# A change to a kernel

A Trainium2 kernel in raw Bass. Each change is traced through the code before it is run; then its result is given, and at the end why.

## The inputs

The reference program's inputs, by name, type and shape:

~~~text
x: float32 [16, 256, 128]
ctx_1024: float32 [16, 1601, 128]
L0_attn_Wqk: float32 [128, 256]
L0_attn_bqk: float32 [256]
L0_attn_Wv: float32 [128, 128]
L0_attn_bv: float32 [128]
L0_attn_Wn: float32 [128, 16]
L0_attn_bn: float32 [16]
L0_attn_Wo: float32 [128, 128]
L0_attn_bo: float32 [128]
L0_xattn_Wq: float32 [128, 128]
L0_xattn_Wk: float32 [128, 128]
L0_xattn_Wv: float32 [128, 128]
L0_xattn_Wo: float32 [128, 128]
L0_ffn_wqkv: float32 [2, 128, 1536]
L0_ffn_q_scale: float32 [2, 64]
L0_ffn_k_scale: float32 [2, 64]
L0_ffn_wo: float32 [2, 512, 128]
L0_ffn_ln_g: float32 [2, 128]
L0_ffn_ln_b: float32 [2, 128]
L0_ffn_w1: float32 [2, 128, 682]
L0_ffn_b1: float32 [2, 682]
L0_ffn_w2: float32 [2, 341, 128]
L0_ffn_b2: float32 [2, 128]
~~~

## The kernel

This version passes the check below. Parts that the changes do not touch are left out, as marked.

~~~python
from contextlib import ExitStack
import concourse.bass as bass
from concourse import mybir
from concourse.bass import ds
F32 = mybir.dt.float32
BF16 = mybir.dt.bfloat16
I32 = mybir.dt.int32
ALU = mybir.AluOpType
ACT = mybir.ActivationFunctionType
AX = mybir.AxisListType
P = 128
B, S, D = 16, 256, 128
# ... lines 13 to 19 left out
CTX = 1601
ST = (CTX + P - 1) // P
CTXP = ST * P
KCH = CTXP // HG
VCH = [(0, 4), (4, 7), (7, 10), (10, 13)]
CH = 512
NCH = T // CH
FH, FD = 8, 64
# ... lines 28 to 33 left out
def aligned_loop(nc, eng, times):
    return nc.Fori(0, times, engines=bass.OrderedEngineSet([eng.engine]), head_slot={eng.engine: 0})
def shift_in(sp, shifted, zT, landed, n):
    sp.dma_start(shifted[n % 4][0:64, :], zT[0:64, n * S:(n + 1) * S]).then_inc(landed[n % 4], 16)
    sp.dma_start(shifted[n % 4][64:P, 1:S], zT[64:P, n * S:(n + 1) * S - 1]).then_inc(landed[n % 4], 16)
def layer_norm(nc, tag, norms, src, dst, loads=(), zeros=(), gain=None, source=None,
# ... lines 40 to 44 left out
    with ExitStack() as ctx:
        sb = lambda name, shape, dt: ctx.enter_context(nc.sbuf_tensor(f"{tag}_{name}", shape, dt))
        ps = lambda name, shape: ctx.enter_context(nc.psum_tensor(f"{tag}_{name}", shape, F32))
        sem = lambda name: ctx.enter_context(nc.semaphore(f"{tag}_{name}"))
        square = [sb(f"square{n}", [P, CH], F32) for n in range(NCH)]
        rstd = [sb(f"rstd{g}", [P, CH], F32) for g in range(NG)]
        rsquare = [sb(f"rsquare{g}", [P, CH], F32) for g in range(NG)]
        mean = [ps(f"mean{u}", [P, CH]) for u in range(2)]
        var = [ps(f"var{g}", [P, CH]) for g in range(NG)]
        wide = [ps(f"wide{u}", [P, CH]) for u in range(4)]
        means = mean if project is not None else [*mean, wide[0], wide[1]]
        MB = len(means)
        at = [slice(n * CH, (n + 1) * CH) for n in range(NCH)]
# ... lines 58 to 61 left out
        if loads or source is not None:
            @block.sync
            def _(sp):
                if source is not None:
                    for n in range(NCH):
                        sp.dma_start(src[:, at[n]], source[:, at[n]]).then_inc(arrived[n], 16)
                for tile, dram in loads:
                    sp.dma_start(tile, dram).then_inc(landed, 16)
                if next_shift is not None:
                    shifted, batches_landed = next_shift
                    sp.wait_ge(cleared, len(zeros))
                    for n in range(4):
                        sp.wait_ge(normed, base + n // 2 + 1)
                        shift_in(sp, shifted, dst, batches_landed, n)
                if loads:
                    sp.wait_ge(landed, 16 * len(loads))
# ... lines 78 to 84 left out
        def _(pe):
# ... lines 86 to 114 left out
            def keep_warm(times):
                for _ in range(times):
# ... lines 117 to 184 left out
def retention(nc, zT, w, vb):
    CK = 64
    NB = 3
    with ExitStack() as ctx:
        sb = lambda name, shape, dt=F32: ctx.enter_context(nc.sbuf_tensor(f"r_{name}", shape, dt))
        ps = lambda name, shape: ctx.enter_context(nc.psum_tensor(f"r_{name}", shape, F32))
        sem = lambda name: ctx.enter_context(nc.semaphore(f"r_{name}"))
# ... lines 192 to 202 left out
        even = ps("even", [P, CH])
        odd = ps("odd", [P, CH])
# ... lines 205 to 222 left out
        def _(pe):
            def project(n, u):
# ... lines 225 to 229 left out
                pe.matmul(psk, w["wk"][:, :], staged[u][:, :], start=True, stop=True).then_inc(k_projected, 1)
# ... lines 231 to 296 left out
                for m in range(HL):
                    act.activation(qm[u][:, m, :], q32[u][:, :], ACT.Copy,
                                   scale=w["rowmask"][:, m:m + 1]).then_inc(qm_ready, 1)
            def take_out(n):
                act.wait_ge(mixed, n + 1)
                to = zT[:, ds(n * S, S)].rearrange("p (t e q) -> p t e q", e=2, q=CK)
                for e in range(2):
                    act.activation(to[:, :, e, :], pso[e].rearrange("p (t q) -> p t q", q=CK), ACT.Copy).then_inc(o_ready, 1)
            act.mul(nbn[:, :], w["bn"][:, :], -1.0).then_inc(neg_bn, 1)
            act.wait_ge(neg_bn, 1)
            def turn(n, u):
                keys(n + 2, (u + 2) % NB)
                inverse(n + 2, (u + 2) % NB)
                take_out(n)
                split_queries(n + 2, (u + 2) % NB)
            for n in range(2):
                keys(n, n)
                inverse(n, n)
                split_queries(n, n)
            turns(act, turn)
        @block.vector
        def _(dve):
            def tokens(n, u):
                dve.wait_ge(kv_projected, n + 1)
                dve.tensor_tensor(kv[u][:, :, :], pskv[:, :, :],
                                  w["bkv"][:, :].unsqueeze(1).broadcast_to([P, 2, 2 * D]), ALU.add).then_inc(kv_ready, 1)
            def queries(n, u):
                dve.wait_ge(n_exp, n + 1)
                dve.scalar_tensor_tensor(q32[u][:, :], psnq[:, 1, :], w["bq"][:, 0:1], inv_n[u][:, :],
                                         ALU.add, ALU.mult).then_inc(q_ready, 1)
            def mask(n, g):
                if g == 0:
                    dve.wait_ge(scored, n + 1)
                rows = lambda x: x[:, :, :, :].rearrange("p t m q -> p (t m) q")
                dve.tensor_tensor(rows(pm[g]), rows(sc[g]), w["causal"][:, :].unsqueeze(1).broadcast_to([P, 2 * HL, CK]),
                                  ALU.mult).then_inc(masked, 1)
            def keep_states(n):
                dve.wait_ge(summed, n + 1)
                dve.tensor_tensor(state[:, :, :], pss, w["same_head"][:, :].unsqueeze(1).broadcast_to([P, 3, D]),
                                  ALU.mult).then_inc(state_ready, 1)
            def turn(n, u):
                mask(n, 0)
                keep_states(n)
                for g in range(1, HG):
                    mask(n, g)
                tokens(n + 2, (u + 2) % NB)
                queries(n + 2, (u + 2) % NB)
            for n in range(2):
                queries(n, n)
                tokens(n, n)
            turns(dve, turn)
        @block.gpsimd
        def _(pool):
            def stage(n, u):
                if past(n, NB):
                    pool.wait_ge(kv_projected, n - NB + 1)
                from_batch = min(n, B - 1) if isinstance(n, int) else n
                pool.tensor_copy(staged[u][:, :], zT[:, ds(from_batch * S, S)]).then_inc(z_staged, 1)
            def turn(n, u):
                pool.wait_ge(kv_ready, n + 1)
                if past(n, NB):
                    pool.wait_ge(mixed, n - NB + 1)
                if past(n, 1):
                    pool.wait_ge(beaten, n)
                pool.tensor_tensor(pool_beat[:, :], w["bq"][:, :], w["bk"][:, :], ALU.add).then_inc(beaten, 1)
                for m in range(HL):
                    pool.tensor_copy(vb[u][:, :, :, m, HD * m:HD * (m + 1)],
                                     kv[u][:, :, D:2 * D].rearrange("p t (g m d) -> p t g m d", g=HG, m=HL)[:, :, :, m, :]
                                     ).then_inc(v_set, 1)
                if not isinstance(n, int) or n + 3 < B + 2:
                    stage(n + 3, u)
            for n in range(3):
                stage(n, n)
            for n in range(NB):
                turn(n, n)
            with aligned_loop(nc, pool, 3) as i:
                for u in range(NB):
                    turn(NB * i + NB + u, u)
            for n in range(4 * NB, B):
                turn(n, n % NB)
# ... lines 377 to 390 stand in the diff
        sem = lambda name: ctx.enter_context(nc.semaphore(f"x_{name}"))
        cT, v, kx, qx = tiles["cT"], tiles["v"], tiles["kx"], tiles["qx"]
        kp, krest = sb("kp", [P, PARTS, CTXP], BF16), sb("krest", [P, KCUT])
        qp, qrest = sb("qp", [P, PARTS, S], BF16), sb("qrest", [P, P])
        vnext = sb("vnext", [P, ST, D])
        probs = [[sb(f"probs{s}{y}", [P, 2, 2, S]) for y in range(2)] for s in range(4)]
        oT, zq = sb("oT", [P, S]), sb("zq", [P, S])
        pss = [ps(f"pss{b}", [P, 2, 2, S]) for b in range(3)]
        acc = ps("acc", [P, CH])
        psp = ps("psp", [P, CH])
        c_landed = [sem(f"c_landed{u}") for u in range(2)]
        stacked = [sem(f"stacked{u}") for u in range(2)]
        first_projected, first_hi, first_rest = sem("first_projected"), sem("first_hi"), sem("first_rest")
        first_mid, first_lo = sem("first_mid"), sem("first_lo")
        projected, freed = sem("projected"), sem("freed")
        k_cut, q_cut, v_set, z_copied = sem("k_cut"), sem("q_cut"), sem("v_set"), sem("z_copied")
        scored, weighed, mixed, o_ready = sem("scored"), sem("weighed"), sem("mixed"), sem("o_ready")
        block = ctx.enter_context(nc.Block())
        FIRST = [(pss[2][:, 0, 0, :], [qp[:, b, :] for b in range(PARTS)], probs[0][1], S)] + [
            (pss[c // 2][:, c % 2, :, :].rearrange("p e l -> p (e l)")[:, 0:KCH],
             [kp[:, b, c * KCH:(c + 1) * KCH] for b in range(PARTS)], probs[c][0], KCH) for c in range(HG)]
        def rest_of(i):
            _, _, tile, size = FIRST[i]
            return tile[:, :, :, :].rearrange("p y e l -> p (y e l)")[:, 0:size]
        def uses_before(n):
            return V0 if isinstance(n, int) and n == 0 else V0 - 2 + (OUT_AT + 2) * n
        def piece_use(n, kind, c):
            return uses_before(n) + PIECES.index((kind, c))
        def out_use(n, c):
            if isinstance(n, int) and n >= B - 2:
                return uses_before(B - 1) + 2 * (n - (B - 2)) + c
            return uses_before(n + 1) + OUT_AT + c
        def bank(k, h):
            return (k + h) % 3
        def turns(eng, body):
            for n in range(B):
                body(n, n % 2, n // 2, n % 3, last=n == B - 1)
        @block.sync
        def _(sp):
            def load(m, par):
                sp.dma_start(cT[par][:, :], context[m, :, :]).then_inc(c_landed[par], 16)
            def stack_queries(par):
                for b in range(PARTS):
                    sp.dma_start(qx[par][b:P:4, :, :],
                                 qp[:, :, :].rearrange("p a l -> p (a l)")).then_inc(stacked[par], 16)
            def stack_keys(par, half):
                at = slice(half * HALF, (half + 1) * HALF)
                for b in range(PARTS):
                    sp.dma_start(kx[par][b:P:4, :, at], kp[:, b, at]).then_inc(stacked[par], 16)
            def turn(n, par):
                sp.wait_ge(scored, n * PAIRS + 1)
# ... lines 442 to 448 stand in the diff
                    load(n + 3, 1 - par)
            load(1, 1)
            sp.wait_ge(first_lo, 1)
            stack_queries(0)
            for half in range(2):
                sp.wait_ge(first_lo, 3 + 2 * half)
                stack_keys(0, half)
            sp.wait_ge(projected, V0)
            load(2, 0)
            for n in range(B - 1):
                turn(n, n % 2)
            sp.wait_ge(stacked[1], B // 2 * PACKED)
        @block.tensor
        def _(pe):
# ... lines 463 to 474 stand in the diff
                                        cT[0][:, j * P:(j + 1) * P], w["wv"][:, :], start=True, stop=True)
                    ins.then_inc(projected, 1)
            def project_queries(n, c):
                if c == 0:
                    pe.wait_ge(z_copied, n + 1)
                begin(piece_use(n, "q", c))
                for r in range(HL):
                    ins = pe.matmul(psp[32 * r:32 * r + 32, 0:P], w["wq"][:, 32 * r:32 * r + 32],
                                    zq[:, c * P:(c + 1) * P], start=True, stop=True)
                ins.then_inc(projected, 1)
            def project_keys(n, par, half, c):
                if c == 0:
                    pe.wait_ge(c_landed[par], (half + 1) * 16)
                begin(piece_use(n, "k", c))
                for r in range(HL):
                    ins = pe.matmul(psp[32 * r:32 * r + 32, 0:KCUT], w["wk"][:, 32 * r:32 * r + 32],
                                    cT[par][:, c * KCUT:(c + 1) * KCUT], start=True, stop=True)
                ins.then_inc(projected, 1)
            def project_values(n, par, j):
                begin(piece_use(n, "v", j))
                for r in range(HL):
                    ins = pe.matmul(psp[32 * r:32 * r + 32, 0:D], cT[par][:, j * P + 32 * r:j * P + 32 * r + 32],
                                    w["wv"][:, :], start=True, stop=True)
                ins.then_inc(projected, 1)
            def project_out(n, c):
                begin(out_use(n, c))
                for r in range(HL):
                    ins = pe.matmul(psp[32 * r:32 * r + 32, 0:P], w["wo"][:, 32 * r:32 * r + 32],
                                    oT[:, c * P:(c + 1) * P], start=True, stop=True)
                ins.then_inc(projected, 1)
            def score(n, par, half, k, p):
                if p == 0:
                    pe.wait_ge(stacked[par], (half + 1) * PACKED)
                if not (isinstance(n, int) and n == 0 and p < 1):
                    pe.wait_ge(weighed, n * UNITS + 2 * p - 1)
                for e in range(2):
                    g, j = divmod(2 * p + e, ST)
                    for a in range(PARTS):
                        for r in range(HL):
                            rows = slice(32 * r, 32 * r + 32)
                            ins = pe.matmul(pss[bank(k, 2 * p + r // 2)][:, r % 2, e, :], kx[par][rows, g, j * P:(j + 1) * P],
                                            qx[par][rows, g, a * S:(a + 1) * S], start=(a == 0), stop=(a == PARTS - 1))
                ins.then_inc(scored, 1)
            def mix(n, p):
                if p == 0 and not (isinstance(n, int) and n == 0):
                    pe.wait_ge(o_ready, n)
                pe.wait_ge(weighed, n * UNITS + 2 * p + 2)
                for e in range(2):
                    u = 2 * p + e
                    g, j = divmod(u, ST)
                    if j == 0:
                        pe.wait_ge(v_set, n * HG + g + 1)
                    for r in range(HL):
                        ins = pe.matmul(acc[32 * r:32 * r + 32, 0:S], v[:, j, g, r, :],
                                        probs[SLOT[p]][r // 2][:, r % 2, e, :], start=(u == 0), stop=(u == UNITS - 1))
                ins.then_inc(mixed, 1)
            def turn(n, par, half, k, last=False):
                first = isinstance(n, int) and n == 0
                for p in range(PAIRS):
                    if p + 1 < PAIRS:
                        score(n, par, half, k, p + 1)
                    elif not last:
                        score(n + 1, 1 - par, half + par, k + 1, 0)
                    if p < OUT_AT and not last:
                        kind, c = PIECES[p]
                        if kind == "q":
                            project_queries(n, c)
                        elif kind == "k":
                            project_keys(n, 1 - par, half, c)
                        else:
                            project_values(n, 1 - par, c)
                    if OUT_AT <= p < OUT_AT + 2 and not first:
                        project_out(n - 1, p - OUT_AT)
                    if p > 0:
                        mix(n, p - 1)
# ... lines 550 to 555 stand in the diff
            pe.wait_ge(o_ready, B)
            for c in range(2):
                project_out(B - 1, c)
        @block.gpsimd
        def _(pool):
            def turn(n, par, half, k, last=False):
                if not last:
                    if not (isinstance(n, int) and n == 0):
                        pool.wait_ge(z_copied, n)
                        pool.wait_ge(projected, uses_before(n))
                    pool.tensor_copy(zq[:, :], zT[:, ds((n + 1) * S, S)]).then_inc(z_copied, 1)
            turns(pool, turn)
        @block.scalar
        def _(act):
            def first_part(i):
                act.wait_ge(first_projected, i + 1)
                act.activation(FIRST[i][1][0], FIRST[i][0], ACT.Copy).then_inc(first_hi, 1)
            def second_part(i):
                act.wait_ge(first_rest, i + 1)
                act.activation(FIRST[i][1][1], rest_of(i), ACT.Copy).then_inc(first_mid, 1)
            def turn(n, par, half, k, last=False):
                first = isinstance(n, int) and n == 0
                for p in range(PAIRS):
                    before = max((q for q in range(p) if SLOT[q] == SLOT[p]), default=None)
                    if before is None:
                        before = max(q for q in range(PAIRS) if SLOT[q] == SLOT[p]) - PAIRS
                    act.wait_ge(scored, n * PAIRS + p + 1)
                    if not (first and before < 0):
                        act.wait_ge(mixed, n * PAIRS + before + 1)
                    for y in range(2):
                        act.activation(probs[SLOT[p]][y][:, :, :, :], pss[bank(k, 2 * p + y)][:, :, :, :], ACT.Sigmoid,
                                       scale=HD ** -0.5).then_inc(weighed, 1)
            first_part(0)
            for i in range(1, len(FIRST)):
                first_part(i)
                second_part(i - 1)
            second_part(len(FIRST) - 1)
            turns(act, turn)
        @block.vector
        def _(dve):
            def rest_part(i):
                dve.wait_ge(first_hi, i + 1)
                dve.tensor_tensor(rest_of(i), FIRST[i][0], FIRST[i][1][0], ALU.subtract).then_inc(first_rest, 1)
            def last_part(i):
                dve.wait_ge(first_mid, i + 1)
                dve.tensor_tensor(FIRST[i][1][2], rest_of(i), FIRST[i][1][1], ALU.subtract).then_inc(first_lo, 1)
            def cut_keys(n, c):
                at = slice(c * KCUT, (c + 1) * KCUT)
                use, done = piece_use(n, "k", c), (n * KN + c) * 3
                dve.wait_ge(projected, use + 1)
                dve.tensor_copy(kp[:, 0, at], psp[:, 0:KCUT]).then_inc(k_cut, 1)
                dve.wait_ge(k_cut, done + 1)
                dve.tensor_tensor(krest[:, :], psp[:, 0:KCUT], kp[:, 0, at], ALU.subtract).then_inc(freed, 1)
                dve.wait_ge(freed, use + 1)
                dve.tensor_copy(kp[:, 1, at], krest[:, :]).then_inc(k_cut, 1)
                dve.wait_ge(k_cut, done + 2)
                dve.tensor_tensor(kp[:, 2, at], krest[:, :], kp[:, 1, at], ALU.subtract).then_inc(k_cut, 1)
            def cut_queries(n, c):
                at = slice(c * P, (c + 1) * P)
                use, done = piece_use(n, "q", c), (n * 2 + c) * 3
                dve.wait_ge(projected, use + 1)
                dve.tensor_copy(qp[:, 0, at], psp[:, 0:P]).then_inc(q_cut, 1)
                dve.wait_ge(q_cut, done + 1)
                dve.tensor_tensor(qrest[:, :], psp[:, 0:P], qp[:, 0, at], ALU.subtract).then_inc(freed, 1)
                dve.wait_ge(freed, use + 1)
                dve.tensor_copy(qp[:, 1, at], qrest[:, :]).then_inc(q_cut, 1)
                dve.wait_ge(q_cut, done + 2)
                dve.tensor_tensor(qp[:, 2, at], qrest[:, :], qp[:, 1, at], ALU.subtract).then_inc(q_cut, 1)
            def copy_values(use, a, b):
                dve.wait_ge(projected, use + 1)
                dve.tensor_copy(vnext[:, a:b, :],
                                psp[:, 0:(b - a) * P].rearrange("p (t n) -> p t n", n=P)).then_inc(freed, 1)
            def set_values(n, g, copied):
                dve.wait_ge(freed, copied)
                if not (isinstance(n, int) and n == 0):
                    dve.wait_ge(mixed, (n - 1) * PAIRS + ((g + 1) * ST + 1) // 2)
                lo = g * HL * HD
                dve.tensor_copy(v[:, :, g, :, HD * g:HD * (g + 1)],
                                vnext[:, :, lo:lo + HL * HD].rearrange("p j (h d) -> p j h d", h=HL)).then_inc(v_set, 1)
            def take_out(n):
                dve.wait_ge(mixed, (n + 1) * PAIRS)
                dve.tensor_copy(oT[:, :], acc[:, 0:S]).then_inc(o_ready, 1)
            def add(n, c):
                dve.wait_ge(projected, out_use(n, c) + 1)
                at = ds(n * S + c * P, P)
                dve.tensor_tensor(xT[:, at], psp[:, 0:P], xT[:, at], ALU.add).then_inc(freed, 1)
            def turn(n, par, half, k, last=False):
                first = isinstance(n, int) and n == 0
                if not last:
                    dve.wait_ge(stacked[par], (half + 1) * PACKED)
                    cut_queries(n, 0)
                if not first:
                    take_out(n - 1)
                if not last:
                    cut_queries(n, 1)
                if not first:
                    set_values(n, HG - 1, uses_before(n))
                if not last:
                    for c in range(KN):
                        cut_keys(n, c)
                    for j in range(ST):
                        copy_values(piece_use(n, "v", j), j, j + 1)
                    for g in range(HG - 1):
                        set_values(n + 1, g, piece_use(n, "v", ST - 1) + 1)
                if not first:
                    for c in range(2):
                        add(n - 1, c)
            rest_part(0)
            for i in range(1, len(FIRST)):
                rest_part(i)
                last_part(i - 1)
            last_part(len(FIRST) - 1)
            for c in range(V0):
                copy_values(c, *VCH[c])
            for g in range(HG):
                set_values(0, g, V0)
            turns(dve, turn)
            take_out(B - 1)
            for c in range(2):
                add(B - 1, c)
def local_and_gate(nc, tag, norms, gates, zT, w, staged, hs, moved, landed, layer, xT=None, out=None, stored=None):
    KEYS = [[(0, P, 0, P)], [(WINDOW, WINDOW + P, 0, WINDOW), (P, S, WINDOW, P)]]
    HALF = FH // 2
    QK = 2 * FH
    PH = FH // 2
    ones_mean, eps, pick, run = norms["ones_mean"], norms["eps"], norms["pick"], norms["runs"]
    norms["runs"] += 1
    base, NG = run * NCH, NCH // 4
    mean_ready, centered, square_ready, var_ready, log_ready, guess_ready, refined, spread, scaled_out = norms["sems"]
    folded, bias_ready, up, gelu_ready, gate_ready, down, gate_added = gates
    runs, passes = layer * NCH, layer * NCH * HC
    LAST = (B - 1, (B - 1) % 4, (B - 1) // 4)
    with ExitStack() as ctx:
        sb = lambda name, shape, dt=F32: ctx.enter_context(nc.sbuf_tensor(f"{tag}_{name}", shape, dt))
        ps = lambda name, shape: ctx.enter_context(nc.psum_tensor(f"{tag}_{name}", shape, F32))
        sem = lambda name: ctx.enter_context(nc.semaphore(f"{tag}_{name}"))
        tabA, tabB = sb("tabA", [P, 2, 2, FD]), sb("tabB", [P, 2, 2, FD])
        square = sb("square", [P, QK, FD])
        direct = [[sb(f"direct{u}{t}", [P, QK, FD]) for t in range(2)] for u in range(2)]
        raw = [sb(f"raw{t}", [P, QK, FD]) for t in range(2)]
        turned_half = [sb(f"turned_half{t}", [P, QK, FD]) for t in range(2)]
        sumsq, inv_norm = sb("sumsq", [P, 2, QK]), [sb(f"inv_norm{u}", [P, 2, QK]) for u in range(2)]
        root, tmp_a, tmp_b = sb("root", [P, 2, QK]), sb("tmp_a", [P, 2, QK]), sb("tmp_b", [P, 2, QK])
        qT = [sb(f"qT{u}", [P, PH, S]) for u in range(2)]
        kT = [sb(f"kT{u}", [P, PH, S]) for u in range(2)]
        vt = [sb(f"vt{u}", [P, 2, INNER]) for u in range(2)]
        vmid = [sb(f"vmid{u}", [P, INNER]) for u in range(2)]
        neg_sim = [sb(f"neg_sim{b}", [P, FH, P]) for b in range(2)]
        prob = [sb(f"prob{b}", [P, FH, P]) for b in range(2)]
        probT = [sb(f"probT{b}", [P, FH, P]) for b in range(2)]
        neg_top = [sb(f"neg_top{b}", [P, FH]) for b in range(2)]
        total, inv_total = [sb(f"total{b}", [P, FH]) for b in range(2)], [sb(f"inv_total{b}", [P, FH]) for b in range(2)]
        oT = sb("oT", [P, PH, S])
        beat = sb("beat", [P, 1])
        psq, psk = ps("psq", [P, FH, FD]), ps("psk", [P, FH, FD])
        psvy = ps("psvy", [P, CH])
        pss = [ps(f"pss{e}", [P, PH, P]) for e in range(2)]
        pst = [ps(f"pst{h}", [P, HALF, P]) for h in range(2)]
        pso = ps("pso", [P, PH, P])
        bias = sb("bias", [P, 2 * HC])
        flat = lambda tile: tile[:, :, :].rearrange("p a b -> p (a b)")
        halves = lambda tile: [flat(tile)[:, 0:CH], flat(tile)[:, CH:2 * CH]]
        squared_chunk = [x for u in range(2) for t in range(2) for x in halves(direct[u][t])]
        rstd, rsquare = halves(raw[0]), halves(raw[1])
        gelu = [*halves(turned_half[0]), halves(turned_half[1])[0]]
        gated = [[*halves(neg_sim[0]), halves(prob[0])[0]], [*halves(neg_sim[1]), halves(prob[1])[0]]]
        means = [flat(psk), flat(psq)]
        var = [flat(pss[0]), flat(pss[1])]
        wide = [[flat(pst[0]), flat(pst[1]), flat(pso), flat(psk)], [flat(psq), flat(pss[1]), flat(psq), flat(pss[1])]]
        psg, psa, psy = [flat(pss[0]), flat(pst[0]), flat(pso)], [psvy[:, :], flat(pst[1]), flat(psk)], flat(psq)
        at = [slice(n * CH, (n + 1) * CH) for n in range(NCH)]
        summed_out = sem("summed_out") if out is not None else None
        ready = sem("ready")
        q_projected, k_projected, squared = sem("q_projected"), sem("k_projected"), sem("squared")
        raw_q, raw_k, straight_q, straight_k = sem("raw_q"), sem("raw_k"), sem("straight_q"), sem("straight_k")
        first_cleared = sem("first_cleared")
        summed, halved, joined = sem("summed"), sem("halved"), sem("joined")
        newton, rooted, scaled = sem("newton"), sem("rooted"), [sem(f"scaled{t}") for t in range(2)]
        flipped_q, flipped_k, placed_q, placed_k = sem("flipped_q"), sem("flipped_k"), sem("placed_q"), sem("placed_k")
        v_projected, v_ready = sem("v_projected"), sem("v_ready")
        mid_landed = [sem(f"mid_landed{u}") for u in range(2)]
        scored, masked, exped = sem("scored"), sem("masked"), sem("exped")
        inverted, normed, turned, copied = sem("inverted"), sem("normed"), sem("turned"), sem("copied")
        valued, o_ready, out_ready, added = sem("valued"), sem("o_ready"), sem("out_ready"), sem("added")
        block = ctx.enter_context(nc.Block())
        def exists(x):
            return not isinstance(x[0], int) or 0 <= x[0] < B
        def at_least(eng, sem, value):
            if not isinstance(value, int) or value > 0:
                eng.wait_ge(sem, value)
        def later(x, by):
            n, r, q = x
            return n + by, (r + by) % 4, q + (r + by) // 4
        def turns(eng, body, per):
            for n in range(-2, 2):
                body((n, n % 4, n // 4))
            with aligned_loop(nc, eng, (B - 4) // per) as i:
# ... lines 753 to 766 left out
        def _(sp):
            def shift(n):
                sp.wait_ge(v_projected, 2 * n - 6)
                shift_in(sp, staged, zT, landed, n)
            def middle(n):
                sp.wait_ge(v_ready, 2 * n + 2)
                if n >= 2:
                    sp.wait_ge(valued, 2 * n - 2)
                sp.dma_start(vmid[n % 2][0:64, :], vt[n % 2][64:P, 0, :]).then_inc(mid_landed[n % 2], 16)
                sp.dma_start(vmid[n % 2][64:P, :], vt[n % 2][0:64, 1, :]).then_inc(mid_landed[n % 2], 16)
            def shift_sum(n):
                sp.wait_ge(added, n + 1)
                sp.dma_start(hs[0:64, n * S:(n + 1) * S], zT[0:64, n * S:(n + 1) * S]).then_inc(moved[n // 2], 16)
                sp.dma_start(hs[64:P, n * S + 1:(n + 1) * S], zT[64:P, n * S:(n + 1) * S - 1]).then_inc(moved[n // 2], 16)
# ... lines 781 to 788 left out
            for u in range(2):
                sp.wait_ge(mid_landed[u], B // 2 * 32)
            if out is not None:
                for n in range(NCH):
                    sp.wait_ge(summed_out, n + 1)
                    sp.dma_start(out[:, n * CH:(n + 1) * CH], xT[:, n * CH:(n + 1) * CH]).then_inc(stored, 16)
                sp.wait_ge(stored, 16 * NCH)
            else:
                for n in range(4):
                    sp.wait_ge(gate_added, runs + n // 2 + 1)
                    shift_in(sp, staged, zT, landed, n)
# ... lines 800 to 840 left out
        def _(pe):
# ... lines 842 to 921 left out
            def turn_over(x, b, h, scores_of=None):
                if scores_of and exists(scores_of):
                    pe.wait_ge(masked, 4 * scores_of[0] + 2)
                if exists(x):
# ... lines 926 to 928 left out
                    for m in range(HALF):
                        ins = pe.transpose(pst[h][:, m, :], prob[b][:, HALF * h + m, :], w["identity"][:, :])
# ... lines 931 to 1018 left out
            def widen(n, c):
# ... lines 1020 to 1025 left out
                for m, to in ((HC + c, psg[c]), (c, psa[c])):
                    ins = pe.matmul(to, w["w1"][:, m * P:(m + 1) * P], hs[:, ds(n * CH, CH)],
# ... lines 1028 to 1054 left out
            assert HC == 3
# ... lines 1056 to 1086 left out
        def _(dve):
# ... lines 1088 to 1134 left out
            def mask(x, b, h):
                if exists(x):
# ... lines 1137 to 1144 left out
                    for head in range(HALF * h, HALF * h + HALF):
# ... lines 1146 to 1150 left out
            def norm(x, b, h):
                if exists(x):
                    n, _, _ = x
                    c, at = 4 * n + 2 * b + h, slice(HALF * h, HALF * h + HALF)
# ... lines 1155 to 1157 left out
                    dve.tensor_tensor(prob[b][:, at, :], prob[b][:, at, :],
                                      inv_total[b][:, at].unsqueeze(2).broadcast_to([P, HALF, P]), ALU.mult).then_inc(normed, 1)
# ... lines 1160 to 1209 left out
            def add_gated(n):
                dve.wait_ge(down, runs + n + 1)
                here = ds(n * CH, CH)
# ... lines 1213 to 1257 left out
        def _(act):
# ... lines 1259 to 1296 left out
            def exps(x, b, h):
                if exists(x):
# ... lines 1299 to 1302 left out
                    for head in range(HALF * h, HALF * h + HALF):
# ... lines 1304 to 1307 left out
            def copy(x, b, h):
                if exists(x):
# ... lines 1310 to 1312 left out
                    act.activation(probT[b][:, HALF * h:HALF * h + HALF, :], pst[h][:, :, :], ACT.Copy).then_inc(copied, 1)
# ... lines 1314 to 1378 left out
def build(nc, a, out):
    with ExitStack() as ctx:
# ... lines 1381 to 1407 left out
        with ExitStack() as c1:
            w, loads = tiles_for(nc, c1, "w1", {
                "wq": (a["r_wq"], [P, D]), "wk": (a["r_wk"], [P, D]), "wn": (a["r_wn"], [P, D]),
# ... lines 1411 to 1417 left out
        with ExitStack() as c2:
            w, loads = tiles_for(nc, c2, "w2", {
                "wq": (a["x_wq"], [P, D]), "wk": (a["x_wk"], [P, D]), "wv": (a["x_wv"], [P, D]),
                "wo": (a["x_wo"], [P, D])})
            s2 = lambda name, shape, dt=F32: c2.enter_context(nc.sbuf_tensor(f"x_{name}", shape, dt))
            tiles = {"cT": [s2(f"cT{u}", [P, CTXP]) for u in range(2)], "v": s2("v", [P, ST, HG, HL, 32]),
                     "kx": [s2(f"kx{u}", [P, HG, CTXP], BF16) for u in range(2)],
                     "qx": [s2(f"qx{u}", [P, HG, PARTS * S], BF16) for u in range(2)]}
            loads.append((tiles["cT"][0][:, :], a["context"][0, :, :]))
# ... lines 1427 to 1449 left out
def tiles_for(nc, ctx, tag, table):
    tiles = {k: ctx.enter_context(nc.sbuf_tensor(f"{tag}_{k}", shape, F32)) for k, (_, shape) in table.items()}
    return tiles, [(tiles[k][tuple(slice(None) for _ in shape)], dram) for k, (dram, shape) in table.items()]
def layouts(x, ctx_1024, L0_attn_Wqk, L0_attn_bqk, L0_attn_Wv, L0_attn_bv, L0_attn_Wn, L0_attn_bn, L0_attn_Wo,
# ... lines 1454 to 1462 left out
    context = np.zeros((B, D, CTXP), np.float32)
    context[:, :, 0:CTX] = np.asarray(ctx_1024).transpose(0, 2, 1)
# ... lines 1465 to 1476 left out
    half = np.arange(0, FD, 2, dtype=np.float32)
    place = np.arange(S, dtype=np.float32)
    freq = (place[:, None] * (np.float32(1.0) / np.float32(10000.0) ** (half / np.float32(FD)))[None, :]).astype(np.float32)
    power = (place - S // 2) / np.float32(WINDOW // 2)
    xpos = ((half + 0.4 * FD) / (1.4 * FD))[None, :].astype(np.float64) ** power[:, None]
# ... lines 1482 to 1523 left out
~~~

## The check

Each version is built for the chip and then run in the instruction-level simulator with its race detector on. The run must end, and the outputs must be finite and agree with the reference within bounds. A version can fail by a data race, a semaphore race, a deadlock, NaN or inf, wrong values, a read of memory that it has not written, or a refusal by the build. The simulator fills memory that was never written with NaN and refuses most reads of bytes that still belong to an earlier tile. The race detector takes semaphore waits and drains, with what follows from them, as order. Queue order serves between TensorE's matmuls and transposes, except in the row-tile case below; on another engine it does not order a compute instruction's write after an earlier compute instruction's read, whatever the distance. It also counts as data races, when nothing orders them, two engines on one PSUM bank and 32-partition quadrant, reads included; two matmuls from different row tiles of one tiling mode into one bank and quadrant; and two Pool instructions in which different Q7 cores both read or both write the same 16 partitions, the cores being counted from each operand's start partition. A wait on an engine's compute instruction covers its earlier compute instructions. Most reads of SBUF or PSUM bytes last written under another tensor's name are refused, padding included.

## Change 1, to the kernel above

~~~diff
--- before.py
+++ after.py
@@ -377,14 +377,16 @@
 def cross_attention(nc, zT, xT, w, tiles, context):
     PAIRS = HG * ST // 2
     UNITS = HG * ST
-    KCUT, KN = CTXP // 8, 8
+    KN = 9
+    KCUT = -(-CTX // KN)
     PACKED = 9 * 16
     HALF = CTXP // 2
     SLOT = [p % 3 for p in range(18)] + [0, 1, 2, 3, 0, 1, 2, 3]
     PIECES = [("q", c) for c in range(2)] + [("k", c) for c in range(KN)] + [("v", j) for j in range(ST)]
     OUT_AT = len(PIECES)
     V0 = len(VCH)
-    assert len(SLOT) == PAIRS and OUT_AT + 2 < PAIRS
+    FIRST_HALF = -(-HALF // KCUT)
+    assert len(SLOT) == PAIRS and OUT_AT + 2 <= PAIRS
     with ExitStack() as ctx:
         sb = lambda name, shape, dt=F32: ctx.enter_context(nc.sbuf_tensor(f"x_{name}", shape, dt))
         ps = lambda name, shape: ctx.enter_context(nc.psum_tensor(f"x_{name}", shape, F32))
@@ -442,7 +444,7 @@
                 sp.wait_ge(q_cut, 6 * (n + 1))
                 stack_queries(1 - par)
                 for half in range(2):
-                    sp.wait_ge(k_cut, 3 * KN * n + (half + 1) * 3 * KN // 2)
+                    sp.wait_ge(k_cut, 3 * KN * n + 3 * (FIRST_HALF, KN)[half])
                     stack_keys(1 - par, half)
                 if n + 3 < B:
                     sp.wait_ge(projected, piece_use(n, "v", ST - 1) + 1)
@@ -463,12 +465,16 @@
             def begin(use):
                 if not (isinstance(use, int) and use == 0):
                     pe.wait_ge(freed, use)
+            def idle_products(times):
+                for _ in range(times):
+                    pe.matmul(acc[:, :], w["wk"][:, :], cT[0][:, 0:CH], start=True, stop=True)
             def project_first():
                 pe.matmul(FIRST[0][0], w["wq"][:, :], zT[:, 0:S], start=True, stop=True).then_inc(first_projected, 1)
                 for c in range(HG):
                     pe.matmul(FIRST[1 + c][0], w["wk"][:, :], cT[0][:, c * KCH:(c + 1) * KCH],
                               start=True, stop=True).then_inc(first_projected, 1)
                 for c in range(V0):
+                    idle_products((0, 3, 1, 1)[c])
                     begin(c)
                     for j in range(*VCH[c]):
                         ins = pe.matmul(psp[:, (j - VCH[c][0]) * P:(j - VCH[c][0] + 1) * P],
@@ -550,6 +556,7 @@
                     elif not first:
                         mix(n - 1, PAIRS - 1)
             project_first()
+            idle_products(2)
             score(0, 0, 0, 0, 0)
             turns(pe, turn)
             mix(B - 1, PAIRS - 1)
~~~

### Trace

1. The hunks, in order:
   - Constants: `KN` 8 to 9, and `KCUT` from `CTXP // 8` to `-(-CTX // KN)`. These set the shape of `krest`, the slices of `kp`, `psp` and `cT`, `PIECES`, `OUT_AT`, and most use numbers on `projected` and `freed`.
   - `FIRST_HALF` is added and the assert loosens from `<` to `<=`.
   - sync `turn`: the wait on `k_cut` before `stack_keys`.
   - tensor: new `idle_products`, writing PSUM `acc` and reading `w["wk"]` and `cT[0][:, 0:CH]`, with no semaphore.
   - Calls: `idle_products((0, 3, 1, 1)[c])` inside `project_first`, and `idle_products(2)` between `project_first()` and `score(0, 0, 0, 0, 0)`.

2. Numbers. `ST` = 13 and `CTXP` = 1664. `SLOT` has 18 + 8 = 26 entries and must equal `PAIRS = HG * ST // 2`, so `HG` = 4, `UNITS` = 52, `KCH` = 416. `KCUT` = ceil(1601/9) = 178, against 208 before. `OUT_AT` = 2 + 9 + 13 = 24, and 24 + 2 = 26 meets the new assert. `krest` shrinks, so no space sum is needed.

3. Do nine pieces cover what is read? They write `kp` columns 0 to 1601; `stack_keys` reads up to 1664. Columns 1602 to 1663 are written, under the same name, by the first batch: `kp[:, b, c * KCH:(c + 1) * KCH]` for four c covers 4 × 416 = 1664. Context columns from 1601 on are zero (`np.zeros((B, D, CTXP)`), so those keys are 0 in batch 0 and would be 0 in every batch. The retained values are right. `cT` is read up to 1602 of 1664, in bounds. The bf16 piece starts are 356c bytes, a multiple of the element size.

4. Is the `k_cut` wait right? `cut_keys` adds 3 per piece, 27 per batch. `HALF` = 832 and `FIRST_HALF` = ceil(832/178) = 5. For n = 0 the waits are 15 and 27, for n = 7 they are 204 and 216, and for n = 14 they are 393 and 405. Five pieces cover columns 0 to 889, so half 0 (0 to 831) is complete, and later pieces start at 890, clear of the half-0 DMA read. Half 1 needs pieces 4 to 8, all in by 27. The next batch's writes to `kp` follow `dve.wait_ge(stacked[par], (half + 1) * PACKED)`, with 3 + 6 = 9 DMAs of 16 per batch. This closes.

5. Do the use numbers stay consistent? `uses_before(0)` = 4; batch 0 has 24 pieces and no output, ending at 28, and `uses_before(1)` = 2 + 26 = 28. Batch 1 pieces take 28 to 51, `out_use(0, c)` = 52 and 53, and `uses_before(2)` = 54. For n = 14, `out_use` = `uses_before(15)` + c = 392 + c, and for n = 15 it is 394 + c. Each use has one increment of `projected` and one of `freed`.

6. Does `OUT_AT + 2 == PAIRS` deadlock? At p = 25 of turn n, PE issues `score(n + 1, ..., 0)`, then `project_out(n - 1, 1)`, then `mix(n, 24)`. The score waits for `stacked` of the next batch, fed by cuts of pieces at p = 0 to 10, all issued before. It also waits `weighed` (n+1)·52 − 1, from the pair scored at p = 24; ScalarE's slot wait for pair 25 is `mixed` n·26 + 22, given by `mix(n, 21)` at p = 22. `project_out(n - 1, 1)` needs `freed` from `add(n - 1, 0)`, behind `set_values(n + 1, 2)`, which waits `mixed` n·26 + 20, given at p = 20. No cycle.

7. Is `oT` safe at the tighter spacing? `take_out(n)` in VectorE's turn n + 1 follows `add(n - 1, 1)`, which waited `projected` at `out_use(n - 1, 1) + 1`, so both reads of `oT` are done. The write of `krest` in a new piece follows the `k_cut` wait at `done + 1`, which covers the previous piece's last read. Both close.

8. Does `idle_products` harm `acc`? Its output is [128, 512] fp32, one 2 KiB bank, with fp32 operands from SBUF: legal. The Trainium skill's PSUM page says `first_mm` clears the bits of the bank in the quadrants written, so the later `start=(u == 0)` of `mix(0, 0)` overwrites columns 0 to 255 afresh. The only reader, `take_out(0)`, waits `mixed` 26, after those matmuls. No other engine uses `acc` meanwhile. The TensorE writes to `acc`, all from one row tile, follow one another in order. This closes.

9. Who writes `cT[0]` beside the new reads? Batch 0's context arrives before this block through `loads.append((tiles["cT"][0][:, :], a["context"][0, :, :]))`, and the printed `sp.wait_ge(landed, 16 * len(loads))` is in the loading phase. The next writer is in sync's block:
   `sp.wait_ge(projected, V0)` then `load(2, 0)`, which is `sp.dma_start(cT[0][:, :], context[2, :, :])`.
   `projected` reaches 4 at the last matmul of `project_first`'s loop, c = 3. The groups called inside the loop (3, 1, 1) come before their own group's increment: the one at c = 3 precedes the fourth increment on the same queue, and a wait on an engine's compute instruction covers its earlier compute instructions. Those five reads are closed.

10. And the last two? `idle_products(2)` runs after `project_first()` returns, hence after the fourth increment. Its matmuls carry no `then_inc`. The first PE increment that covers them is `scored` 1, on `score(0, 0, 0, 0, 0)`. Does sync wait for that before `load(2, 0)`? Its sequence is `load(1, 1)`, `first_lo` 1, `stack_queries(0)`, `first_lo` 3 and 5 with `stack_keys`, `projected` 4, `load(2, 0)`, and only then `turn(0, 0)` with `sp.wait_ge(scored, n * PAIRS + 1)`. The `first_lo` waits trace back to `first_projected`, raised before any idle product. So every wait before the DMA is satisfiable with both idle matmuls still outstanding.

11. Can order come the other way? The idle products wait on nothing after `begin(3)`, so they are not ordered after the DMA either. The write covers all of `cT[0]`, the read columns 0 to 511 on all 128 partitions: a real overlap. The Trainium skill's overview calls the engines independent processors and unsynchronised access to the same memory a hazard. `project_values` and later reads of `cT[0]` come through `c_landed[0]` and are unaffected.

12. Weighing. The nine-piece split, the half thresholds, the use arithmetic and the output steps in the last two pairs all close. One fault remains, met early in the block: two TensorE reads of `cT[0]` against the DMA of batch 2, with no wait between them on any schedule. The values would be harmless, since `acc` is overwritten, but a detector that counts semaphore order reports the pair. The forecast is a data race on `cT[0]`.

Verdict before the run: it fails with a data race (chance of passing: 4 in 100).

### Result

The version failed with a data race.

~~~text
RaceCondition: Single-core race (core 0)
WRITE(x_cT0) without proper synchronization with prior op READ(x_cT0) which is PE instruction #1579, but this WRITE is only synchronized with PE instructions through #1577. The current op is SDMA packets on HWDGE queue of SP (qSPDynamicHW) engines 0,1,2,3,4,5,6,7,8,9,10,11,12,13,14,15 (#36 on engine 0).
Prior Instruction I-1552 :  PE Matmult out=[dt.float32@x_acc_set:[[512, 128], [1, 512]]] in=[dt.float32@x_cT0_set:[[1664, 128], [1, 512]], dt.float32@w2_wk_set:[[128, 128], [1, 128]]] start_tensor_calc=True stop_tensor_calc=True tile_size=(128, 128) tile_position=(0, 0) 
Current Instruction I-1300 :  SP DMACopy wait:S[x_projected]>=4 out=[dt.float32@x_cT0_set:[[1664, 128], [1, 1664]]] in=[dt.float32@in_context_set+425984:[[1664, 128], [1, 1664]]] queue=qSPDynamicHW mode=Copy oob_is_err=True cce_op=AluOpType.bypass single_packet=False ant_dge_precooked=True  update:S[x_c_landed0]+=16
~~~

## Trying a fix

Steps 10 and 11 found this fault: `wait:S[x_projected]>=4` covers PE only through #1577, while the read of `x_cT0` is PE #1579, from `idle_products(2)`. `load(2, 0)` must wait for a later PE increment, and `scored` 1 is the first one behind both products.

~~~diff
--- before.py
+++ after.py
@@ -457,4 +457,5 @@
                 stack_keys(0, half)
             sp.wait_ge(projected, V0)
+            sp.wait_ge(scored, 1)
             load(2, 0)
             for n in range(B - 1):
~~~

`scored` 1 sits on the last matmul of `score(0, 0, 0, 0, 0)`, behind every idle product, so all reads of `cT[0]` before `load(2, 0)` are covered. That score needs only `stacked[0]` at 144, from nine DMAs that sync issues before the new wait, so no cycle arises. No tile or count changes. The remaining risk is a second fault hidden by this early one, in the nine-piece split or the tighter output steps, whose arithmetic closes. Chance of passing: 92 in 100.

The patched version passed the check.

The run confirms that `sp.wait_ge(scored, 1)` clears the reported pair and that no second fault shows; the patched version was not run on a chip. The patch cures the fault for the check and keeps the whole change. It gives up overlap of `load(2, 0)` with the stacking DMAs and the first score. An increment on the last idle product, with sync waiting for that instead, would mend it more tightly.

## Why change 1 failed

The deciding rule, from the check and the message, is that only a wait or a drain orders the DMA's write after the reads. Before the change, the last matmul of the `V0` loop was the last read of this `cT[0]`, so `sp.wait_ge(projected, V0)` covered every one.

The code makes a chip's results safe: the products land in `acc`, `mix(0, 0)` overwrites columns 0 to 255, and `take_out` reads only `acc[:, 0:S]`.

On a chip. Only the checker objects to this; by the code and the pages no harm to the result on a chip follows (not run).

The trace in hindsight. Steps 10 and 11 decide the case, and they hold. Step 9 closes the five in-loop idle products (0 + 3 + 1 + 1), issued before the fourth `projected` increment, and step 10 takes up the two issued after it. Recounted and right: 9 × 178 = 1602 columns, `k_cut` waits 15 and 27 then 393 and 405, uses 28, 52 and 392, `weighed` (n+1)·52 − 1, `mixed` n·26 + 20 and n·26 + 22. Step 9's loading of batch 0 rests on left-out calling lines. The patched version keeps the nine-piece split and the loosened assert, so its pass agrees with steps 3 to 7, though no run tested those hunks alone.

To carry over. When filler matmuls are added to keep TensorE busy, find the next overwrite of each operand they read and check that a wait or a drain, directly or through other waits, orders it after the last filler, even if the product is discarded. A wait on an increment of the same engine does so only if that increment is issued at or after the last filler.
